# A change to a kernel

A Trainium2 kernel in Tile. Each change is traced through the code before it is run; then its result is given, and at the end why.

## The inputs

From the reference program:

~~~python
kernel_name = 'mk_conv_preact_d2_conv_nhwc96_29db72'
~~~

The reference program's inputs, by name, type and shape:

~~~text
x: float32 [1, 64, 64, 96]
L0_conv_in_proj_w: float32 [96, 384]
L0_conv_conv_w: float32 [192, 1, 3, 3]
L0_conv_conv_b: float32 [192]
L0_conv_x_proj_w: float32 [192, 38]
L0_conv_dt_proj_w: float32 [6, 192]
L0_conv_dt_proj_b: float32 [192]
L0_conv_A_log: float32 [192, 16]
L0_conv_D_skip: float32 [192]
L0_conv_out_proj_w: float32 [192, 96]
L0_conv_ln_g: float32 [192]
L0_conv_ln_b: float32 [192]
L1_conv_W_in: float32 [384, 96]
L1_conv_conv_w: float32 [192, 3]
L1_conv_conv_b: float32 [192]
L1_conv_W_x: float32 [38, 192]
L1_conv_W_dt: float32 [192, 6]
L1_conv_b_dt: float32 [192]
L1_conv_A_log: float32 [192, 16]
L1_conv_D: float32 [192]
L1_conv_W_out: float32 [96, 192]
~~~

## The kernel

This version passes the check below. Parts that the changes do not touch are left out, as marked.

~~~python
import itertools
from contextlib import ExitStack
import numpy as np
import concourse.bass as bass
import concourse.tile as tile
from concourse import mybir
from concourse._compat import with_exitstack
from concourse.masks import make_identity
F32 = mybir.dt.float32
BF16 = mybir.dt.bfloat16
AF = mybir.ActivationFunctionType
ALU = mybir.AluOpType
PSUM = bass.MemoryType.PSUM
DRAM = bass.MemoryType.DRAM
H = W = 64
L = H * W
C = 96
DI = 192
NS = 16
R = 6
E = R + 2 * NS
P = 128
HALF = DI - P
GRP = 3
NB = 512
NCH = L // NB
CH = 1024
NSC = L // CH
# ... lines 29 to 34 left out
CW = CH + NB
B_ROWS, DT_ROW, C_ROW = 96, 96, 96 + R
ROWS = C_ROW + NS
CB, DTB, DSK, LNG, LNB, ALOG = 0, 2, 4, 6, 8, 10
NVEC = ALOG + NS + NS // 2
# ... lines 40 to 42 left out
    at = (nodes + 1) / 2
# ... lines 44 to 50 left out
DIRS = 4
WT = 192
WIN = WCLASS[0][2]
# ... lines 54 to 57 left out
    at = (nodes + 1) / 2
# ... lines 59 to 66 left out
def free(ap, *dims, at=0):
    return bass.AP(ap.tensor, ap.offset + at, [list(ap.ap[0]), *(list(d) for d in dims)])
def window_classes(t):
    found, at = [], 0
# ... lines 71 to 76 left out
    part, (step, n) = ap.ap
    return bass.AP(ap.tensor, ap.offset + (n - 1) * step, [list(part), [-step, n]])
def group_norm_scale(nc, sb, ps, grp, stats, name):
    mv = sb.tile([C, 2], F32, name=f"mv_{name}")
    nc.vector.bn_aggr(mv, stats)
    mean, dev, rstd = (sb.tile([C, 1], F32, name=f"{x}_{name}") for x in ("mean", "dev", "rstd"))
# ... lines 83 to 88 left out
    nc.tensor.matmul(p1, grp, dev, start=True, stop=True)
# ... lines 90 to 99 left out
    lay = {}
# ... lines 101 to 105 left out
        lay[key] = [
            sb.tile([P, n], F32, name=f"{key}0_{name}"),
            sb.tile([HALF, n], F32, name=f"{key}1_{name}"),
        ]
# ... lines 110 to 112 left out
def load_layer1(nc, sb, vec, w_z, w_x, dt_w, w_out):
    lay = {}
    lay["vec"] = sb.tile([P, NVEC], F32, name="vec_1")
# ... lines 116 to 122 left out
    for t in range(2):
        raw = sb.tile([P, E], F32, name=f"w_x_raw{t}")
        w_o = sb.tile([P, C], F32, name=f"w_out{t}_1")
        for to, src in ((raw, w_x), (w_o, w_out)):
# ... lines 127 to 133 left out
        for copy in range(3):
# ... lines 135 to 143 left out
def conv_in(nc, lay, u, sb, ps, w_in, conv_w, taps, shifted, dbl, name):
    wi = sb.tile([C, 2 * P], F32, name=f"wi_{name}")
    nc.sync.dma_start(wi, w_in)
    cw = sb.tile([C, taps, 2 * P], F32, name=f"cw_{name}")
# ... lines 148 to 153 left out
    for c in range(NCH):
        col = bass.ts(c, NB)
        for t in range(2):
            pc = ps.tile([P, NB], F32, tag="conv", bufs=3, name=f"pc_{name}_{c}_{t}")
# ... lines 158 to 165 left out
        pd = ps.tile([E, NB], F32, tag="dbl", bufs=2, name=f"pd_{name}_{c}")
        over_inner(nc, pd, lay["w_x"], u[:, 0, col], u[0:HALF, 1, col])
        nc.vector.tensor_copy(dbl[:, col], pd)
def make_dt(nc, tc, lay, t, dt, dbl_dram, name):
    bias = lay["vec"][:, DTB + t : DTB + t + 1]
    with tc.tile_pool(name=f"dt_{name}", bufs=2) as sb, tc.tile_pool(
        name=f"dtp_{name}", bufs=2, space=PSUM
    ) as ps:
        for c in range(NCH):
# ... lines 175 to 177 left out
            pv = ps.tile([P, NB], F32, tag="pv", name=f"pv_{name}_{c}")
# ... lines 179 to 191 left out
        row = dbl_dram[first + n : first + n + 1, bass.ts(c, CH)]
# ... lines 193 to 202 left out
            cc.append(pools["C"].tile([P, CH], F32, tag="C", name=f"C_{tag}_{c}"))
# ... lines 204 to 206 left out
        for gi, (backward, cum) in enumerate(gates):
# ... lines 208 to 236 left out
def layer0_front(nc, tc, out, keep, k, x, xT_dram, name):
# ... lines 238 to 240 left out
    with tc.tile_pool(name=f"front{name}", bufs=1) as sb, tc.tile_pool(
        name=f"frontp{name}", bufs=1, space=PSUM
    ) as ps:
# ... lines 244 to 252 left out
        stats = sb.tile([C, NCH, nc.vector.BN_STATS_DIM], F32, name=f"stats0{name}")
        for c in range(NCH):
            pt = ps.tile([C, NB], F32, tag="tr", bufs=2, name=f"pt{name}_{c}")
            for j in range(NB // P):
                nc.tensor.transpose(pt[:, bass.ts(j, P)], xt[:, c * (NB // P) + j, :], k["ident"])
# ... lines 258 to 261 left out
        rows = NB // W
        for c in range(NCH):
            nc.vector.tensor_scalar(
                pad[:, 1 + c * rows : 1 + (c + 1) * rows, 1 : W + 1],
                xT[:, bass.ts(c, NB)].rearrange("p (h w) -> p h w", w=W),
                mean0, rstd0, ALU.subtract, ALU.mult,
# ... lines 268 to 271 left out
def tap_weights(nc, sb, w_in, conv_w, taps, name):
    wi = sb.tile([C, 2 * P], F32, name=f"wi_{name}")
    nc.sync.dma_start(wi, w_in)
    cw = sb.tile([C, taps, 2 * P], F32, name=f"cw_{name}")
    nc.scalar.dma_start(
        cw.rearrange("p k d -> p (k d)"),
        conv_w.rearrange("o k d -> o (k d)").to_broadcast([C, taps * 2 * P]),
    )
    for j in range(taps):
        nc.vector.tensor_mul(cw[:, j, :], cw[:, j, :], wi)
    return cw
class Ordered:
    def __init__(self, of, tc, last=None):
        self.of, self.tc, self.engine, self.last = of, tc, last is not None, last or {}
    def __getattr__(self, name):
# ... lines 287 to 293 left out
        def call(*args, **kw):
            ins = it(*args, **kw)
# ... lines 296 to 305 left out
class Layer0:
    def __init__(self, nc, tc, k, lay, x, w_in, conv_w, w_out, x1, stats, dram, flag):
        self.raw, self.tc, self.nc = nc, tc, Ordered(nc, tc)
        self.k, self.lay, self.x, self.x1, self.stats = k, lay, x, x1, stats
        self.w_in, self.conv_w, self.w_out, self.dram, self.flag = w_in, conv_w, w_out, dram, flag
    def half(self, hf):
        return slice(hf * HALF, (hf + 1) * HALF)
    def load_x(self, sb):
        n = L // P
        self.xt = sb.tile([P, 2 * CW], F32, tag="wda_0", name="xt").rearrange(
            "p (n c) -> p n c", c=C
        )
        rows = self.x.rearrange("(p c) d -> p c d", c=n)
        for q in range(4):
            part = slice(q * n // 4, (q + 1) * n // 4)
            (self.nc.scalar if q % 2 else self.nc.sync).dma_start(self.xt[:, part, :], rows[:, part, :])
    def load_taps(self, sb):
        nc = self.nc
        self.wi = sb.tile([C, 2 * P], F32, name="wi_0")
        nc.sync.dma_start(self.wi, self.w_in)
        self.cw = sb.tile([C, 9, 2 * P], F32, name="cw_0")
        nc.scalar.dma_start(
            self.cw.rearrange("p k d -> p (k d)"),
            self.conv_w.rearrange("o k d -> o (k d)").to_broadcast([C, 9 * 2 * P]),
        )
    def load_later(self, res, sb):
        nc = self.nc
        self.taps = sb.tile([P, 9], F32, name="taps_0")
        nc.sync.dma_start(self.taps, self.conv_w[0, :, P : 2 * P].rearrange("k d -> d k"))
        self.w_o = res.tile([P, 2, P], F32, name="w_o_0")
        nc.gpsimd.memset(self.w_o, 0.0)
        nc.sync.dma_start(self.w_o[:, 0, 0:C], self.w_out[0:P])
        for hf in range(2):
            nc.sync.dma_start(self.w_o[self.half(hf), 1, 0:C], self.w_out[P:DI])
    def front(self, sb, ps):
        nc, k, x1 = self.nc, self.k, self.x1
        n = L // P
        stats = sb.tile([C, NCH, nc.vector.BN_STATS_DIM], F32, name="stats0")
        for b in range(NCH):
            pt = ps.tile([C, NB // P, P], F32, tag="tr", bufs=4, name=f"pt_{b}")
            for j in range(NB // P):
                nc.tensor.transpose(pt[:, j, :], self.xt[:, b * (NB // P) + j, :], k["ident"])
            nc.vector.bn_stats(stats[:, b, :], pt.rearrange("c j p -> c (j p)"))
            nc.scalar.copy(
                free(x1, (n, P), (1, NB // P), at=b * (NB // P)),
                free(pt, (1, P), (P, NB // P)),
            )
        mean, rstd = group_norm_scale(nc, sb, ps, k["grp"], stats, "0")
        shift = sb.tile([C, 1], F32, name="shift0")
        nc.vector.scalar_tensor_tensor(shift, mean, -1.0, rstd, ALU.mult, ALU.mult)
        side = WT // H
        for s in range(2):
            nc.vector.tensor_scalar(
                free(self.edge, (H + 2, side + 1), (1, H), at=(s * (side + 2) + 1 - s) * (H + 2) + 1),
                free(x1, (1, side + 1), (W, H), at=s * (W - side - 1)),
                mean, rstd, ALU.subtract, ALU.mult,
            )
        rows = NB // W
        for c in (0, NCH - 1, *range(1, NCH - 1)):
            to = self.pad[:, 1 + c * rows : 1 + (c + 1) * rows, 1 : W + 1]
            of = x1[:, bass.ts(c, NB)].rearrange("p (h w) -> p h w", w=W)
            if c in (NCH - 1, 3, 5):
                nc.scalar.activation(to, of, AF.Identity, scale=rstd, bias=shift)
            else:
                nc.vector.tensor_scalar(to, of, mean, rstd, ALU.subtract, ALU.mult)
    def window_inputs(self, sb, ps):
        nc, lay, side = self.nc, self.lay, WT // H
        n = (side + 2) * (W + 2)
        work = sb.tile([P, 2 * CW], F32, tag="wg_0", name="window_work")
        xw, acc = work[:, 0 : 4 * n], work[:, 4 * n : 4 * n + DIRS * WT]
        for cols in range(2):
            px = ps.tile([P, 2, NB], F32, tag="px", name=f"pxw_{cols}")
            for i, first in enumerate((0, side)):
                lines = (side, 2)[i]
                of = (
                    free(self.edge, (H + 2, lines), (n, 2), (1, H + 2), at=first * (H + 2)) if cols
# ... lines 382 to 387 left out
                nc.tensor.matmul(
                    px[:, i, 0:width], self.wi[:, P : 2 * P], of, start=True, stop=True
                )
                at = 2 * (cols * n + first * (W + 2))
                to, of = xw[:, at : at + width], px[:, i, 0:width]
                if i:
                    nc.vector.tensor_copy(to, of)
                else:
                    nc.scalar.copy(to, of)
        for j in range(9):
            for cols in range(2):
                dy, dx = (j % 3, j // 3) if cols else (j // 3, j % 3)
                of = free(
                    xw, (W + 2, 2 * side), (1, W), at=2 * cols * n + 2 * dy * (W + 2) + dx
                )
                to = acc[:, 2 * cols * WT : 2 * (cols + 1) * WT].rearrange("p (h w) -> p h w", w=W)
                if j == 0:
                    nc.vector.tensor_scalar(
                        to, of, self.taps[:, 0:1], lay["vec"][:, CB + 1 : CB + 2],
                        ALU.mult, ALU.add,
# ... lines 408 to 412 left out
        for cols in range(2):
            pw = ps.tile([P, 2, side, H], F32, tag="conv", bufs=3, name=f"pw_{cols}")
# ... lines 415 to 432 left out
        for cols in range(2):
# ... lines 434 to 439 left out
        for back in range(2):
# ... lines 441 to 445 left out
    def conv(self, ps):
        nc, rows, side = self.nc, NB // W, WT // H
        made = []
        def evict():
            to, of = made.pop(0)
            nc.scalar.activation(to, of, AF.Identity, bias=self.lay["vec"][:, CB : CB + 1])
            self.convolved += 1
        for c in range(NCH):
            lo, hi = side if c == 0 else 0, rows - side if c == NCH - 1 else rows
            pc = ps.tile([P, NB], F32, tag="conv", bufs=3, name=f"pc_{c}")
# ... lines 456 to 466 left out
            to = c % 2 * NB
            made.append((self.v[:, c // 2, to + lo * W : to + hi * W], at))
# ... lines 469 to 471 left out
    def depthwise(self, sb, ps):
        nc, rows = self.nc, NB // W
        n = (rows + 2) // 2 * (W + 2)
        def project(c):
            px = ps.tile([P, 2, NB], F32, tag="px", name=f"px_{c}")
            for i in range(2):
                for hf in range(2):
                    at = ((2 * c + hf) * rows + i * (rows + 2) // 2) * (W + 2)
                    nc.tensor.matmul(
                        px[self.half(hf), i, 0:n], self.wi[:, P : P + HALF],
                        free(self.pad, (1, n), at=at), start=True, stop=True,
                    )
            xz = sb.tile([P, rows + 2, W + 2], F32, tag="xz", bufs=2, name=f"xz_{c}")
            nc.scalar.copy(free(xz, (n, 2), (1, n)), free(px, (NB, 2), (1, n)))
            return xz
        xz = [project(0), project(1)]
        for c in range(NSC):
            out = self.v[:, c, CH:CW].rearrange("p (h w) -> p h w", w=W)
            for j in range(9):
                at = xz[c][:, j // 3 : j // 3 + rows, j % 3 : j % 3 + W]
                if j == 0:
                    nc.vector.tensor_scalar(
                        out, at, self.taps[:, 0:1], self.lay["vec"][:, CB + 1 : CB + 2],
                        ALU.mult, ALU.add,
                    )
                else:
                    nc.vector.scalar_tensor_tensor(
                        out, at, self.taps[:, j : j + 1], out, ALU.mult, ALU.add
# ... lines 500 to 503 left out
            if c + 2 < NSC:
                xz.append(project(c + 2))
    def finish(self):
        self.convolved = self.tapped = self.finished = 0
        self.gates_done = False
        for c in range(NSC):
            while not (self.gates_done and self.convolved >= 2 * c + 2 and self.tapped > c):
                yield
            self.finish_chunk(c)
            self.finished = c + 1
            yield
    def finish_chunk(self, c):
        nc, d4, rows = self.nc, self.k["d4"], WT
        lo, hi = rows if c == 0 else 0, CH - rows if c == NSC - 1 else CH
        v = self.v[:, c, :]
        if hi == CH:
            nc.scalar.activation(v[:, lo:CW], v[:, lo:CW], AF.Silu)
        else:
            nc.scalar.activation(v[:, lo:hi], v[:, lo:hi], AF.Silu)
            nc.scalar.activation(v[:, CH:CW], v[:, CH:CW], AF.Silu)
        nc.scalar.activation(v[:, lo:hi], v[:, lo:hi], AF.Copy, scale=d4[:, 0:1])
        nc.gpsimd.tensor_scalar(v[:, CH:CW], v[:, CH:CW], d4[:, 1:2], None, ALU.mult)
    def windows(self, sb, ps):
        nc, k, lay, uw = self.nc, self.k, self.lay, self.uw
        dblw_dram = self.dram.tile([E, DIRS, WT], F32, name="dblw_dram")
        classes = [window_classes(t) for t in range(2)]
        n_cols = [n for _, n in classes]
# ... lines 531 to 537 stand in the diff
                    start=(t == 0), stop=(t == 1),
                )
            nc.scalar.copy(dblw[:, 2 * h : 2 * h + 2, :], pd)
        nc.sync.dma_start(dblw_dram, dblw)
        yield
        e, dt, acc, cum = ([None, None] for _ in range(4))
        for t in range(2):
            pv = ps.tile([P, 2, NB], F32, tag="pv", name=f"pvw_{t}")
            for h in range(2):
                nc.tensor.matmul(
                    free(pv, (WIN, 2), (1, WIN), at=h * NB), lay["dt_w"][:, t, :],
                    dblw[0:R, 2 * h : 2 * h + 2, 0:WIN], start=True, stop=True,
                )
            e[t], dt[t] = (sb.tile([P, DIRS, WIN], F32, name=f"w{n}_{t}") for n in ("e", "dt"))
            halves = (2 * WIN, 2), (1, 2 * WIN)
            of = free(pv, (NB, 2), (1, 2 * WIN))
            bias = lay["vec"][:, DTB + t : DTB + t + 1]
            nc.scalar.activation(free(e[t], *halves), of, AF.Abs, bias=bias)
            nc.scalar.activation(free(dt[t], *halves), of, AF.Relu, bias=bias)
            for part in range(2):
                found = classes[t][0]
# ... lines 559 to 568 left out
        def load(key, t):
            flat[key, t] = sb.tile(
                [P, n_cols[t]], F32, name=f"w{key}_{t}"
            )
            share = P // (1 + t)
            for i in range(1 + t):
                nc.sync.dma_start(
                    flat[key, t][i * share : (i + 1) * share, :],
                    rows_dram["BC".index(key), i : i + 1, 0 : n_cols[t]].to_broadcast(
                        [share, n_cols[t]]
# ... lines 579 to 583 left out
        for t in range(2):
            nc.scalar.activation(e[t], e[t], AF.Exp, scale=-1.0)
# ... lines 586 to 588 left out
        for i, (_, b) in enumerate(LOG1P_Q):
            for t in range(2):
                q = sb.tile([P, DIRS, WIN], F32, tag="wq", bufs=2, name=f"wq_{t}_{i}")
                nc.scalar.activation(q, e[t], AF.Square, bias=k["quad"][:, i : i + 1])
                nc.vector.scalar_tensor_tensor(acc[t], q, b, last[t], ALU.add, ALU.mult)
                last[t] = acc[t]
            yield
        for t in range(2):
            nc.vector.scalar_tensor_tensor(dt[t], acc[t], LOG1P_S, dt[t], ALU.mult, ALU.add)
        yield
        for t in (1, 0):
            w = uw[:, t, :, 0:WIN]
            nc.vector.tensor_mul(w, dt[t], w)
            cum[t] = sb.tile([P, DIRS, WIN], F32, tag=f"we_{t}", name=f"wcum_{t}")
            nc.vector.tensor_tensor_scan(
                free(cum[t], (1, DIRS * WIN)), free(k["within"], (1, DIRS * WIN)),
                free(dt[t], (1, DIRS * WIN)), 0.0, ALU.mult, ALU.add,
# ... lines 606 to 611 left out
        for func in (AF.Exp, AF.Sigmoid):
            for t in (1, 0):
                for first, n, steps, at in classes[t][0]:
                    for i in range(n):
# ... lines 616 to 618 left out
                        if func == AF.Exp:
                            nc.scalar.activation(
                                free(da[t], *dims, at=at_i), dt[t][:, :, 0:steps], func, scale=a
                            )
                        else:
                            nc.scalar.activation(
                                free(g[t], *dims, at=at_i), cum[t][:, :, 0:steps], func,
                                scale=a, bias=k["gate_bias"],
# ... lines 627 to 632 left out
                if func == AF.Exp:
                    for first, n, steps, at in classes[t][0]:
# ... lines 635 to 637 left out
                        nc.gpsimd.tensor_tensor(
                            some, some, free(uw[:, t], (0, n), (WT, DIRS), (1, steps)), ALU.mult
# ... lines 640 to 642 left out
        for t in (1, 0):
            found, n_col = classes[t]
            decay, gate = da[t][:, 0:n_col], g[t][:, 0:n_col]
            nc.vector.tensor_mul(gate, gate, flat["B", t])
            yield
            h = flat["B", t]
            nc.vector.tensor_tensor_scan(h, decay, gate, 0.0, ALU.mult, ALU.add)
            yield
            yield
            nc.vector.tensor_mul(gate, h, flat["C", t])
# ... lines 653 to 655 left out
            y = sb.tile([P, DIRS, WT], F32, name="wy_0")
            nc.gpsimd.memset(y, 0.0)
            for ci, (first, n, steps, at) in enumerate(found):
# ... lines 659 to 663 left out
                nc.vector.tensor_reduce(
                    free(total, (1, DIRS * steps)),
                    free(g[t], (1, DIRS * steps), (DIRS * steps, n), at=at),
                    mybir.AxisListType.X, ALU.add,
                )
                nc.vector.tensor_add(part, part, total)
        while self.finished < NSC:
            yield
        self.add_window0(y)
        y1 = ps.tile([P, 2, NB], F32, tag="pv", name="wy_1")
        for h in range(2):
            nc.tensor.matmul(
                y1[:, h, 0 : 2 * WT], self.zero, uw[:, 0, 2 * h : 2 * h + 2, :],
                start=True, stop=False,
            )
            for first, n, steps, at in classes[1][0]:
                for i in range(n):
                    nc.tensor.matmul(
                        free(y1, (WT, 2), (1, steps), at=h * NB), k["fold"][1],
                        free(
                            g[1], (steps, 2), (1, steps), at=at + (i * DIRS + 2 * h) * steps
                        ),
# ... lines 686 to 692 stand in the diff
        worst = []
        for t in range(2):
            n = NS // (1 + t)
            ends = sb.tile([P, n, DIRS], F32, name=f"ends_{t}")
            for first, m, steps, _ in self.classes[t][0]:
                nc.vector.tensor_tensor(
                    ends[:, first : first + m, :],
                    free(lay["A"], (1, m), (0, DIRS), at=A_COL[t] + first),
                    free(self.cum[t], (0, m), (WIN, DIRS), at=steps - 1), ALU.mult,
                )
            worst.append(sb.tile([P, 1], F32, name=f"worst_{t}"))
            nc.vector.tensor_reduce(
# ... lines 705 to 712 stand in the diff
    def add_window0(self, y):
        for d in range(DIRS):
            s = -1 if d % 2 else 1
            if d < 2:
                at = self.v[:, NSC - 1 if d else 0, :]
                to = free(at, (s, WT), at=CH - 1 if d else 0)
                src = free(y, (1, WT), at=d * WT)
            else:
                dims = (CW, NSC), (W, CH // W), (s, WT // H)
                to = free(self.v, *dims, at=W - 1 if d % 2 else 0)
                back = H - 1 if d % 2 else 0
                src = free(
                    y, (s * CH // W, NSC), (s, CH // W), (H, WT // H), at=d * WT + back
                )
            self.nc.vector.tensor_add(to, to, src)
    def add_window1(self, y):
        for d in range(DIRS):
            s = -1 if d % 2 else 1
            if d < 2:
                half = self.half(d)
                to = free(
                    self.v[half, NSC - 1 if d else 0, :], (s, WT), at=CW - 1 if d else CH
                )
                self.nc.vector.tensor_add(to, to, free(y[half], (1, WT), at=d // 2 * NB + d % 2 * WT))
                continue
            for hf in range(2):
                half = self.half(hf)
                dims = (CW, NSC), (W, NB // W), (s, WT // H)
                to = free(self.v[half], *dims, at=CH + (W - 1 if d % 2 else 0))
                first = hf * NB // W
                src = free(
                    y[half], (s * CH // W, NSC), (s, NB // W), (H, WT // H),
                    at=d // 2 * NB + d % 2 * WT + (H - 1 - first if d % 2 else first),
                )
                self.nc.vector.tensor_add(to, to, src)
    def sz(self, c):
        return self.z_tiles[c // 2][:, c % 2 * CW : (c % 2 + 1) * CW]
    def project_z(self, c, ps):
        nc, rows, w_z = self.nc, NB // W, self.lay["w_z"]
        for part in range(3):
            pz = ps.tile([P, NB], F32, tag="conv", bufs=3, name=f"pz0_{c}_{part}")
            for hf in (part,) if part < 2 else range(2):
                at = (2 * c + hf) * rows
                xn = self.pad[:, 1 + at : 1 + at + rows, 1 : W + 1]
                if part < 2:
                    nc.tensor.matmul(pz, w_z[:, 0, :], xn, start=True, stop=True)
                else:
                    nc.tensor.matmul(
# ... lines 761 to 854 stand in the diff
            with tc.tile_pool(name="front0", bufs=1) as fr, tc.tile_pool(
                name="front0p", bufs=1, space=PSUM
            ) as ps:
                load = load(nc)
                next(load)
                self.load_x(win)
                self.load_taps(sb)
                next(load)
# ... lines 863 to 871 stand in the diff
                    nc.gpsimd.tensor_tensor(
                        at, at, free(self.wi, (0, n), (1, 2 * P)), ALU.mult
                    )
# ... lines 875 to 900 stand in the diff
    with tc.tile_pool(name="a", bufs=1) as sb, tc.tile_pool(name="ap", bufs=1, space=PSUM) as ps:
        pad, norm = layer0_front(nc, tc, sb, keep, k, x, xT_dram, "g")
        rows = NB // W
        dbl = sb.tile([E, L], F32, name="dbl0")
        conv_in(
            nc, lay, u, sb, ps, w_in, conv_w, 9,
            lambda c, k: pad[:, c * rows + k // 3 : (c + 1) * rows + k // 3, k % 3 : k % 3 + W],
            dbl, "0",
        )
        nc.sync.dma_start(dbl_rows, dbl)
        dblc = sb.tile([E, L], F32, name="dblc")
        nc.vector.tensor_copy(
            dblc.rearrange("p (w h) -> p w h", h=H), dbl.rearrange("p (h w) -> p w h", w=W)
        )
        nc.scalar.dma_start(dbl_cols, dblc)
    for t in range(2):
        with tc.tile_pool(name=f"seq{t}", bufs=5) as seq:
            def seq_tile(name):
                return seq.tile([P, L], F32, tag="seq", name=f"{name}_{t}")
            def cumulate(dt, name):
                cf, cb = seq_tile(f"cf{name}"), seq_tile(f"cb{name}")
                one = k["ones"][:, 0:1].to_broadcast([P, L])
                nc.vector.tensor_tensor_scan(cf, one, dt, 0.0, ALU.mult, ALU.add)
                nc.vector.tensor_tensor_scan(
                    reverse(cb), one, reverse(dt), 0.0, ALU.mult, ALU.add
# ... lines 926 to 932 left out
            with ExitStack() as st:
                pools = {
                    k: st.enter_context(tc.tile_pool(name=f"{k}_{t}", bufs=n))
                    for k, n in (("B", 4), ("C", 4), ("dA", 4), ("g", 1), ("h", 2))
                }
                yp = st.enter_context(tc.tile_pool(name=f"y_{t}", bufs=1, space=PSUM))
                y = yp.tile([P, L], F32, tag="y", name=f"yr_{t}")
                scan_tile(nc, lay, t, dt, w, gates, dbl_rows, k["fold"], k["gate_bias"], y, pools, f"r{t}")
                dtc, wc = seq_tile("dtc"), seq_tile("wc")
                for to, of in ((dtc, dt), (wc, w)):
                    nc.scalar.copy(
                        to.rearrange("p (w h) -> p w h", h=H), of.rearrange("p (h w) -> p w h", w=W)
                    )
                for c in range(NCH):
                    col = bass.ts(c, NB)
                    nc.vector.scalar_tensor_tensor(
                        u[:, t, col], u[:, t, col], k["d4"][:, t : t + 1], y[:, col], ALU.mult, ALU.add
# ... lines 950 to 952 left out
                scan_tile(nc, lay, t, dtc, wc, gates, dbl_cols, k["fold"], k["gate_bias"], y, pools, f"c{t}")
# ... lines 954 to 960 left out
def layer0_out(nc, tc, k, lay, u, mean0, rstd0, xT_dram, x1, stats):
    with tc.tile_pool(name="e", bufs=2) as sb, tc.tile_pool(name="ep", bufs=2, space=PSUM) as ps:
        gsc = [lay["vec"][:, LNG + t : LNG + t + 1] for t in range(2)]
        bsc = [lay["vec"][:, LNB + t : LNB + t + 1] for t in range(2)]
        mones = k["mones"]
        for c in range(NCH):
            col = bass.ts(c, NB)
            pm = ps.tile([P, NB], F32, tag="pm", name=f"pm_{c}")
            over_inner(nc, pm, mones, u[:, 0, col], u[0:HALF, 1, col])
            sq = sb.tile([P, 2, NB], F32, tag="sq", name=f"sq_{c}")
# ... lines 971 to 982 left out
        for c in range(NCH):
# ... lines 984 to 988 left out
            for t in range(2):
                pz = ps.tile([P, NB], F32, tag="pz", name=f"pz0_{c}_{t}")
                nc.tensor.matmul(pz, lay["w_z"][:, t, :], xn, start=True, stop=True)
                sz = sb.tile([P, NB], F32, tag="sz", name=f"sz0_{c}_{t}")
# ... lines 993 to 996 left out
            po = ps.tile([C, NB], F32, tag="po", name=f"po0_{c}")
# ... lines 998 to 1000 left out
class Layer1:
    def __init__(self, nc, tc, st, k, lay, w_in, conv_w, x1, stats, bc_dram, out, g):
        self.k, self.lay, self.x1, self.bc_dram, self.out = k, lay, x1, bc_dram, out
        self.g = g
        self.pools = {
            n: st.enter_context(tc.tile_pool(name=f"{n}_1{g}", bufs=b))
# ... lines 1007 to 1013 left out
        cw = tap_weights(nc, fix, w_in, conv_w, 3, f"1{g}")
        self.cw = cw
        with tc.tile_pool(name=f"gn1{g}", bufs=1, space=PSUM) as ps:
            self.mean, self.rstd = group_norm_scale(nc, fix, ps, k["grp"], stats, f"1{g}")
        self.shift = fix.tile([C, 1], F32, name=f"shift1{g}")
# ... lines 1019 to 1027 left out
        for n, b in (("f", 2), ("y0", 1), ("y1", 1), ("misc", 1)):
            self.pools[n] = st.enter_context(
                tc.tile_pool(name=f"{n}_1{g}", bufs=b, space=PSUM)
            )
        self.nc = Ordered(nc, tc)
    def tile(self, pool, shape, name, dtype=F32):
        return self.pools[pool].tile(shape, dtype, tag=name, name=f"{name}{self.g}_{self.at}")
    def misc(self, c, shape, name):
        return self.pools["misc"].tile(shape, F32, tag="misc", name=f"{name}{self.g}_{c}")
# ... lines 1037 to 1040 left out
    def vec(self, col, q):
# ... lines 1042 to 1044 left out
        for i, (args, kw) in enumerate(matmuls):
# ... lines 1046 to 1064 left out
    def dt_taps(self, dbl):
        rows = slice(DT_ROW, DT_ROW + R)
        return [(self.lay["dt_w"][rows].rearrange("r t p -> r (t p)"), dbl[rows, :])]
    def front_xn(self, c):
        self.at = c
        self.chunks[c]["xn"] = xn = self.tile("xn", [C, CH + 2], "xn")
        self.nc.scalar.activation(
            xn, self.x1[:, c * CH - 2 : (c + 1) * CH], AF.Identity,
            scale=self.rstd, bias=self.shift,
        )
    def front_u(self, c):
        of, self.at = self.chunks[c], c
# ... lines 1077 to 1083 left out
    def front_z(self, c):
        of, self.at = self.chunks[c], c
        of["sz"] = sz = self.tile("uz", [P, CW], "sz")
# ... lines 1087 to 1093 left out
    def project(self, c, hf, ps):
        w_x, u, half = self.lay["w_x"], self.chunks[c]["u"], self.half1(hf)
# ... lines 1096 to 1100 left out
        col = slice(c * CH + hf * NB, c * CH + (hf + 1) * NB)
        for part, row in ((1, C_ROW), (0, 0)):
# ... lines 1103 to 1106 left out
        of = self.chunks[c]
        self.at = c
        of["dbl"] = dbl = self.tile("dbl", [ROWS, CH], "dbl")
        for hf in range(2):
# ... lines 1111 to 1115 left out
        nc, of = self.nc, self.chunks[c]
        self.at = c
# ... lines 1118 to 1125 left out
        of = self.chunks[c]
        for col in cols:
# ... lines 1128 to 1131 left out
        of = self.chunks[c]
        for col in cols:
# ... lines 1134 to 1138 left out
        nc, of = self.nc, self.chunks[c]
        e, dt, acc = of["e"], of["dt"], of["acc"]
        for col in cols:
# ... lines 1142 to 1151 left out
        for col in cols:
# ... lines 1153 to 1162 left out
        of = self.chunks[c]
# ... lines 1164 to 1166 left out
        for col in cols:
            engine.tensor_mul(of["w"][:, col], of["dt"][:, col], of["u"][:, col])
    def front_dup(self, c):
        of = self.chunks[c]
        self.at = c
# ... lines 1172 to 1181 left out
        of = self.chunks[c]
        return of[name][:, 0:CH] if i < NS else of["dup"][name]
    def front_b(self, c, halves=False):
        nc, of = self.nc, self.chunks[c]
        dbl = of["dbl"]
        self.at = c
# ... lines 1188 to 1190 left out
        copy = nc.gpsimd.tensor_copy if halves else nc.scalar.copy
        for col in (self.part(0), self.part(1)) if halves else (slice(0, CH),):
# ... lines 1193 to 1204 left out
        self.at, of = s, self.units[s]
        c, i = divmod(s, UNIT)
        for part, name in enumerate("BC"):
# ... lines 1208 to 1213 left out
        self.at = s
# ... lines 1215 to 1220 left out
    def spread(self, s):
        self.at = s
        c, i = divmod(s, UNIT)
        self.units[s]["f"] = f = self.tile("f", [P, CH], "f")
        for hf in range(2):
            self.nc.tensor.matmul(
                f[:, self.part(hf)], self.k["pick"][:, i, :],
                self.chunks[c]["B"][:, self.part(hf)], start=True, stop=True,
            )
    def scan(self, s):
        self.at, of = s, self.units[s]
# ... lines 1232 to 1239 left out
        of = self.units[s]
# ... lines 1241 to 1246 left out
        of = self.units[s]
        self.nc.gpsimd.tensor_mul(of["C"], of["C"], of["h"])
    def skip(self, c, q):
        of, self.at = self.chunks[c], c
# ... lines 1251 to 1261 left out
        of = self.chunks[c]
        for hf in range(2):
# ... lines 1264 to 1275 left out
    def gate(self, c, t):
        of, col = self.chunks[c], (slice(0, CH), slice(CH, CW))[t]
        self.at = c
        if t == 0:
            of["v"] = self.tile("v", [P, CW], "v")
        self.nc.vector.tensor_mul(of["v"][:, col], of[f"y{t}"], of["sz"][:, col])
    def out_products(self, c, hf, po):
        v, w_out, half = self.chunks[c]["v"], self.lay["w_out"], self.half1(hf)
        cols = slice(c * CH + hf * NB, c * CH + (hf + 1) * NB)
# ... lines 1285 to 1291 left out
    def turn(self, oc, pt):
        for j in range(NB // P):
            self.nc.tensor.transpose(
                pt[:, j, :], oc[:, j * P : (j + 1) * P], self.k["ident"][0:C, 0:C]
            )
    def write(self, c, hf, ob):
        cols = slice(c * CH + hf * NB, c * CH + (hf + 1) * NB)
        self.nc.sync.dma_start(self.out[cols].rearrange("(k p) d -> p k d", p=P), ob)
    def back(self, c):
        for hf in range(2):
# ... lines 1302 to 1315 left out
        self.at = "end"
        at = self.tile("y0", [P, 2, NB], "y0")
        po = [at[0:C, hf] for hf in range(2)]
        products = [self.out_products(c, hf, po[hf]) for hf in range(2)]
        for part in products:
# ... lines 1321 to 1324 left out
        for part in products:
# ... lines 1326 to 1328 left out
        at = self.tile("f", [P, 2, NB], "f")
        copies = nc.scalar.copy, nc.vector.tensor_copy
        for hf in range(2):
# ... lines 1332 to 1334 left out
        for hf in range(2):
# ... lines 1336 to 1343 left out
        nc, of = self.nc, self.chunks[0]
        self.at = 0
# ... lines 1346 to 1356 left out
        self.at = 0
# ... lines 1358 to 1369 left out
        pd = bank("f", [ROWS, 2, NB], "pd")
        pv = bank("y0", [P, 2, NB], "pv")
# ... lines 1372 to 1419 left out
        for _ in self.softplus(0, tile0, False):
# ... lines 1421 to 1424 left out
        self.at = 0
        sz = of["sz"] = self.tile("uz", [P, CW], "sz")
# ... lines 1427 to 1429 left out
        for at, name in ((c + 1, "u"), (c, "sz")):
# ... lines 1431 to 1436 left out
        more = c + 1 < NSC
# ... lines 1438 to 1465 left out
        wait = lambda n: itertools.repeat(None, n)
# ... lines 1467 to 1513 left out
        for _ in end:
# ... lines 1515 to 1522 left out
):
    nc = tc.nc
    const = ctx.enter_context(tc.tile_pool(name="const", bufs=1))
    dram = ctx.enter_context(tc.tile_pool(name="dram", bufs=1, space=DRAM))
    k = {}
    k["ident"] = ident = const.tile([P, P], F32, name="ident")
    make_identity(nc, ident)
    both = const.tile([P, P], F32, name="both")
# ... lines 1531 to 1541 left out
    k["ones"] = const.tile([P, 1], F32, name="ones")
    nc.gpsimd.memset(k["ones"], 1.0)
    mones = const.tile([P, P], F32, name="mones")
# ... lines 1545 to 1548 left out
    k["ln_eps"] = const.tile([P, 1], F32, name="ln_eps")
    nc.gpsimd.memset(k["ln_eps"], LN_EPS)
    k["quad"] = const.tile([P, len(LOG1P_Q)], F32, name="quad")
    for i, (a, _) in enumerate(LOG1P_Q):
        nc.gpsimd.memset(k["quad"][:, i : i + 1], a)
    k["root"] = const.tile([P, 1], F32, name="root")
# ... lines 1555 to 1559 left out
        lay0["vec"] = const.tile([P, NVEC], F32, name="vec_0")
# ... lines 1561 to 1586 left out
    flag = const.tile([1, 1], mybir.dt.int32, name="flag")
    flag_dram = dram.tile([1, 1], mybir.dt.int32, name="flag_dram")
    def run(general):
        g = "g" if general else ""
        with tc.tile_pool(name=f"one{g}", bufs=1) as one:
# ... lines 1592 to 1594 left out
                with tc.tile_pool(name="res", bufs=1) as res:
# ... lines 1596 to 1613 left out
    columns = [_tiles(v).reshape(2, P).T for v in (conv_b, dt_b, d, g, b)]
    low, high = a_log[P:, : NS // 2], a_log[P:, NS // 2 :]
    return np.concatenate([*columns, a_log[:P], np.concatenate([low, high])], axis=1)
def kernel(**inputs):
# ... lines 1618 to 1649 left out
    args.append(nc.dram_tensor("out_0", (L, C), F32, kind="ExternalOutput").ap())
# ... lines 1651 to 1654 left out
~~~

## The check

Each version is built for the chip and then run in the instruction-level simulator with its race detector on. The run must end, and the outputs must be finite and agree with the reference within bounds. A version can fail by a data race, a semaphore race, a deadlock, NaN or inf, wrong values, a read of memory that it has not written, or a refusal by the build. The simulator fills memory that was never written with NaN and refuses most reads of bytes that still belong to an earlier tile. Tile gives a tile its slot at its first write; tiles of one tag take their slots in the order in which the code first writes them, while other ready work may be reordered; a deadlock over slots is found when the kernel is built.

## Change 1, to the kernel above

~~~diff
--- before.py
+++ after.py
@@ -531,7 +531,9 @@
         rows_dram = self.dram.tile([2, 2, n_cols[0]], F32, name="rows_dram")
         dblw = sb.tile([E, DIRS, WT], F32, name="dblw")
         for h in range(2):
-            pd = ps.tile([E, 2, WT], F32, tag="wp", name=f"pdw_{h}")
+            pd = free(
+                ps.tile([P, NB], F32, tag="wp", name=f"pdw_{h}")[0:E, :], (WT, 2), (1, WT)
+            )
             for t in range(2):
                 nc.tensor.matmul(
                     pd, lay["w_x"][t], uw[0 : P if t == 0 else HALF, t, 2 * h : 2 * h + 2, :],
@@ -686,7 +688,7 @@
                         start=False, stop=(first + i == NS // 2 - 1),
                     )
         self.add_window1(y1)
-        self.cum, self.classes = cum, classes
+        self.cum, self.classes, self.held = cum, classes, n_cols[0]
         self.z_tiles = [sb.tile([P, 2 * CW], F32, tag=f"w{n}_0", name=f"sz_{n}") for n in ("da", "g")]
     def check(self, sb, ps):
         nc, k, lay = self.nc, self.k, self.lay
@@ -705,8 +707,9 @@
                 worst[t], free(ends, (1, n * DIRS)), mybir.AxisListType.X, ALU.max
             )
         nc.vector.tensor_max(worst[1], worst[1], worst[0])
-        pf = ps.tile([1, P], F32, tag="rows", name="pflag")
+        pf = ps.tile([P, NB], F32, tag="conv", bufs=3, name="pflag")[0:1, 0:P]
         nc.tensor.transpose(pf, worst[1], k["ident"])
+        yield
         most = sb.tile([1, 1], F32, name="most")
         nc.vector.tensor_reduce(most, pf, mybir.AxisListType.X, ALU.max)
         nc.vector.tensor_scalar(self.flag, most, GONE, None, ALU.is_gt)
@@ -761,94 +764,134 @@
                         pz[self.half(hf), :], w_z[:, 1, 0:HALF], xn, start=True, stop=True
                     )
             nc.scalar.activation(self.sz(c)[:, part * NB : (part + 1) * NB], pz, AF.Silu)
-    def mean_rows(self, tiles, name):
-        nc, mones = self.nc, self.k["mones"][0]
-        rows = self.rows.tile([P, NB], F32, tag="rows", name=name)
-        for t in range(2):
-            for b in range(4):
-                hf = b % 2
-                part, col = (slice(0, P), hf * NB) if t == 0 else (self.half(hf), CH)
-                nc.tensor.matmul(
-                    rows[32 * b : 32 * b + 32, :], mones[part, 0:32],
-                    tiles[b // 2][part, col : col + NB], start=(t == 0), stop=(t == 1),
-                )
-        return rows
-    def spread(self, rows, c, name):
-        nc, sel = self.nc, self.sel
-        bc = self.bc.tile([P, 3, NB], F32, tag="bc", name=name)
-        for t in range(2):
-            for hf in range(2):
-                to, m = (bc[:, hf, :], P) if t == 0 else (bc[self.half(hf), 2, :], HALF)
-                nc.tensor.matmul(
-                    to, sel[:, c % 2 * 2 + hf, 0:m], rows, start=True, stop=True
-                )
-        return bc.rearrange("p b n -> p (b n)")
-    def tile(self, shape, name, c, bufs=2):
-        return self.sb.tile(shape, F32, tag=name, bufs=bufs, name=f"{name}0_{c}")
-    def out(self, c):
-        for hf in range(2):
-            self.out_half(c, hf)
-    def out_half(self, c, hf):
-        nc, v = self.nc, self.v[:, c, :]
-        cols = slice(c * CH + hf * NB, c * CH + (hf + 1) * NB)
-        po = self.po.tile([P, NB], F32, tag="po", name=f"po0_{c}_{hf}")
-        nc.tensor.matmul(
-            po, self.w_o[:, 0, :], v[:, hf * NB : (hf + 1) * NB], start=True, stop=False
+    def blocks(self, ap, s):
+        return free(ap, (NB, 3), (1, NB // 2), at=s * NB // 2)
+    def turn(self, k):
+        nc, (c, s) = self.nc, divmod(k, 2)
+        pt = self.ps.tile([P, 2, NB], F32, tag=("px", "pv")[k % 2], name=f"ptok_{k}")
+        self.tok[k] = [pt[:, i, h * DI : (h + 1) * DI] for i in range(2) for h in range(2)]
+        for i in range(2):
+            at = (2 * s + i) * P
+            for h in range(2):
+                nc.tensor.transpose(
+                    pt[:, i, 2 * h * P : (2 * h + 1) * P],
+                    self.v[:, c, h * NB + at : h * NB + at + P], self.k["ident"],
+                )
+            nc.tensor.transpose(
+                pt[:, i, P : 2 * P], self.v[:, c, CH + at : CH + at + P], self.k["ident"]
+            )
+    def moments(self, k):
+        nc = self.nc
+        stats, mv = (
+            self.small[:, k % 2, at : at + 4 * n].rearrange("p (b n) -> p b n", n=n)
+            for at, n in ((0, 6), (24, 2))
         )
-        half = self.half(hf)
-        nc.tensor.matmul(po, self.w_o[half, 1, :], v[half, CH:CW], start=False, stop=True)
-        nc.vector.tensor_add(self.x1[:, cols], po[0:C, :], self.x1[:, cols])
-        nc.vector.bn_stats(self.stats[:, 2 * c + hf, :], self.x1[:, cols])
-    def center(self, c):
-        bc = self.spread(self.mean[c // 2], c, f"bm_{c}")
-        self.nc.vector.tensor_sub(self.v[:, c, :], self.v[:, c, :], bc)
-        self.sq[c] = self.tile([P, CW], "sq", c)
-        self.nc.scalar.activation(self.sq[c], self.v[:, c, :], AF.Square)
-    def deviation(self, pair):
-        rows = self.mean_rows([self.sq[2 * pair], self.sq[2 * pair + 1]], f"pq_{pair}")
-        self.rstd[pair] = dev = self.tile([P, NB], "dev", pair)
-        self.nc.scalar.activation(dev, rows, AF.Sqrt, bias=self.k["ln_eps"])
-    def inverse(self, pair):
-        self.nc.vector.reciprocal(self.rstd[pair], self.rstd[pair])
-    def scale(self, c):
-        nc, vec = self.nc, self.lay["vec"]
-        bc = self.spread(self.rstd[c // 2], c, f"br_{c}")
-        parts = slice(0, CH), slice(CH, CW)
-        for t, col in enumerate(parts):
-            v = self.v[:, c, col]
-            nc.vector.scalar_tensor_tensor(
-                v, v, vec[:, LNG + t : LNG + t + 1], bc[:, col], ALU.mult, ALU.mult
-            )
-        for t, col in enumerate(parts):
-            v = self.v[:, c, col]
-            nc.vector.scalar_tensor_tensor(
-                v, v, vec[:, LNB + t : LNB + t + 1], self.sz(c)[:, col], ALU.add, ALU.mult
-            )
-    def norm_and_out(self):
-        self.mean, self.sq, self.rstd = {}, {}, {}
-        for pair in range(2):
-            rows = self.mean_rows([self.v[:, 2 * pair + i, :] for i in range(2)], f"pm_{pair}")
-            self.mean[pair] = self.tile([P, NB], "mean", pair)
-            self.nc.scalar.copy(self.mean[pair], rows)
-        for step, at in (
-            (self.center, 0), (self.center, 1), (self.center, 2), (self.deviation, 0),
-            (self.center, 3), (self.inverse, 0), (self.scale, 0), (self.scale, 1),
-            (self.deviation, 1), (self.inverse, 1), (self.out, 0), (self.scale, 2), (self.out, 1),
-            (self.scale, 3), (self.out, 2),
-        ):
-            step(at)
-        self.check(self.sb, self.rows)
-        self.out(3)
+        for b in range(4):
+            nc.vector.bn_stats(stats[:, b, :], self.tok[k][b])
+        for b in range(4):
+            nc.vector.bn_aggr(mv[:, b, :], stats[:, b, :])
+        self.rstd = self.small[:, k % 2, 32:36]
+        nc.scalar.activation(self.rstd, mv[:, :, 1], AF.Sqrt, bias=self.k["ln_eps"])
+        self.mean = mv[:, :, 0]
+    def inverse(self, k):
+        nc, self.shift = self.nc, self.small[:, k % 2, 36:40]
+        nc.vector.reciprocal(self.rstd, self.rstd)
+        nc.vector.scalar_tensor_tensor(
+            self.shift, self.mean, -1.0, self.rstd, ALU.mult, ALU.mult
+        )
+    def normalize(self, k):
+        for b in range(4):
+            self.nc.scalar.activation(
+                self.normed[k % 3][:, b * DI : (b + 1) * DI], self.tok[k][b], AF.Identity,
+                scale=self.rstd[:, b : b + 1], bias=self.shift[:, b : b + 1],
+            )
+    def turn_back(self, k):
+        nc, n = self.nc, self.normed[k % 3]
+        b0, b1 = (
+            self.ps.tile([P, NB], F32, tag="conv", bufs=3, name=f"pch{t}_{k}") for t in range(2)
+        )
+        for h in range(2):
+            for i in range(2):
+                at = (2 * h + i) * P
+                of = (2 * i + h) * DI + h * HALF
+                nc.tensor.transpose(b0[:, at : at + P], n[:, of : of + P], self.k["ident"])
+        for i in range(2):
+            nc.tensor.transpose(
+                b1[:, i * P : (i + 1) * P], n[:, 2 * i * DI + P : 2 * i * DI + 2 * P],
+                self.k["ident"],
+            )
+        self.back[k] = b0, b1
+    def affine(self, k):
+        nc, vec, (c, s) = self.nc, self.lay["vec"], divmod(k, 2)
+        to = self.blocks(self.v[:, c, :], s)
+        for t, of in enumerate(self.back.pop(k)):
+            n = 2 - t
+            nc.scalar.activation(
+                to[:, 2 * t : 2 + t, :],
+                of[:, 0 : n * NB // 2].rearrange("p (b n) -> p b n", b=n), AF.Identity,
+                scale=vec[:, LNG + t : LNG + t + 1], bias=vec[:, LNB + t : LNB + t + 1],
+            )
+    def gate(self, k):
+        c, s = divmod(k, 2)
+        v, z = self.blocks(self.v[:, c, :], s), self.blocks(self.sz(c), s)
+        (self.nc.gpsimd if k < 6 else self.nc.vector).tensor_mul(v, v, z)
+    def out(self, k):
+        nc, (c, s) = self.nc, divmod(k, 2)
+        v = self.v[:, c, :]
+        po = self.ps.tile([P, NB], F32, tag="wp", name=f"po0_{k}")
+        n, at = NB // 2, s * NB // 2
+        for h in range(2):
+            to, half = po[:, h * n : (h + 1) * n], self.half(h)
+            nc.tensor.matmul(
+                to, self.w_o[:, 0, :], v[:, h * NB + at : h * NB + at + n], start=True, stop=False
+            )
+            nc.tensor.matmul(
+                to, self.w_o[half, 1, :], v[half, CH + at : CH + at + n], start=False, stop=True
+            )
+        x = free(self.x1, (NB, 2), (1, n), at=c * CH + at)
+        nc.vector.tensor_add(x, po[0:C, :].rearrange("p (h n) -> p h n", h=2), x)
+        if s:
+            for h in range(2):
+                b = 2 * c + h
+                nc.vector.bn_stats(self.stats[:, b, :], self.x1[:, b * NB : (b + 1) * NB])
+    def norm_and_out(self, sb):
+        n = 2 * NSC
+        self.tok, self.back = {}, {}
+        self.small = sb.tile([P, 2, 40], F32, name="ln_small")
+        held = sb.tile([P, self.held], F32, tag="wB_0", name="normed")
+        self.normed = [
+            held[:, i * 4 * DI : (i + 1) * 4 * DI] for i in range(3)
+        ]
+        self.turn(0)
+        self.project_z(NSC - 1, self.ps)
+        self.nc.scalar.activation(self.k["root"], self.k["ones"], AF.Sqrt)
+        flag = self.check(sb, self.ps)
+        next(flag)
+        for k in range(n + 3):
+            if k + 1 < n:
+                self.turn(k + 1)
+            if 1 <= k <= n:
+                self.turn_back(k - 1)
+                self.affine(k - 1)
+            if k < n:
+                self.moments(k)
+            if 1 <= k <= n:
+                self.gate(k - 1)
+            if k == 0:
+                next(flag, None)
+            if k >= 2 and k - 2 < n:
+                self.out(k - 2)
+            if k < n:
+                self.inverse(k)
+                self.normalize(k)
     def run(self, load):
         nc, tc, side = self.nc, self.tc, WT // H
         with ExitStack() as st:
             res = st.enter_context(tc.tile_pool(name="l0", bufs=1))
             self.v = res.tile([P, NSC, CW], F32, name="v0")
-            self.sel = res.tile([P, 4, P], F32, name="sel")
             self.zero = res.tile([P, P], F32, name="zero")
-            cw = ExitStack()
             win = st.enter_context(tc.tile_pool(name="win", bufs=1))
-            sb = cw.enter_context(tc.tile_pool(name="conv0", bufs=1))
+            sb = st.enter_context(tc.tile_pool(name="conv0", bufs=1))
             self.pad = sb.tile([C, H + 2, W + 2], F32, name="pad")
             self.edge = sb.tile([C, 2, side + 2, H + 2], F32, name="edge")
             self.uw = sb.tile([P, 2, DIRS, WT], F32, name="uw")
@@ -863,9 +906,6 @@
                 nc.gpsimd.memset(self.pad, 0.0)
                 nc.gpsimd.memset(self.edge, 0.0)
                 nc.gpsimd.memset(self.zero, 0.0)
-                nc.gpsimd.memset(self.sel, 0.0)
-                for b in range(4):
-                    nc.gpsimd.memset(self.sel[32 * b : 32 * b + 1, b, :], 1.0)
                 for some in (slice(0, 5), slice(5, 9)):
                     n = some.stop - some.start
                     at = self.cw[:, some, :]
@@ -875,26 +915,17 @@
                 self.front(fr, ps)
                 self.load_later(res, sb)
                 next(load)
-            ps = cw.enter_context(tc.tile_pool(name="conv0p", bufs=1, space=PSUM))
+            ps = st.enter_context(tc.tile_pool(name="conv0p", bufs=1, space=PSUM))
             self.window_inputs(win, ps)
             next(load)
             work = self.windows(win, ps)
             steps = self.conv(ps), self.depthwise(sb, ps), work, self.finish()
             for _ in itertools.zip_longest(*steps):
                 next(work, None)
-            for c in range(NSC):
+            for c in range(NSC - 1):
                 self.project_z(c, ps)
-            nc.scalar.activation(self.k["root"], self.k["ones"], AF.Sqrt)
-            cw.close()
-            pools = [
-                st.enter_context(tc.tile_pool(name=n, bufs=b, **kw))
-                for n, b, kw in (
-                    ("ln", 1, {}), ("lnr", 1, {"space": PSUM}), ("lnb", 2, {"space": PSUM}),
-                    ("lno", 1, {"space": PSUM}),
-                )
-            ]
-            self.sb, self.rows, self.bc, self.po = pools
-            self.norm_and_out()
+            self.ps = ps
+            self.norm_and_out(win)
 def layer0_general(nc, tc, k, lay, x, w_in, conv_w, u, xT_dram, dram, keep):
     dbl_rows = dram.tile([E, L], F32, name="dbl_rows")
     dbl_cols = dram.tile([E, L], F32, name="dbl_cols")
~~~

### Trace

1. The diff, hunk by hunk.
 - `windows`: `pd` becomes a 384-column view of a [128,512] tile of PSUM tag `wp`.
 - `windows` end: stores `self.held = n_cols[0]`.
 - `check`: `pf` moves from tag `rows` to tag `conv`; a `yield` makes it a generator.
 - LayerNorm: the row-mean and `sel` helpers go. New are `blocks`, `turn`, `moments`, `inverse`, `normalize`, `turn_back`, `affine`, `gate` and a new `out`. They use PSUM tags `px`, `pv`, `conv`, `wp`, SBUF `ln_small` and tag `wB_0`.
 - `run`: `sel` and its memsets go; `conv0` and `conv0p` stay open; `project_z(3)` and the `root` activation move into `norm_and_out`.

2. `pd`: `(WT, 2), (1, WT)` on `[0:E, :]` has shape [38,2,192], contiguous, 1536 bytes in one 2 KiB bank. The matmuls and `scalar.copy(dblw[:, 2 * h : 2 * h + 2, :], pd)` see the same shape as before.

3. PSUM room. Visible tags of `conv0p`: `px` 2 banks, `pv` 2, `conv` 3, `wp` 1, which is 8. Does the new code add a ninth? `ptok` is [128,2,512] in `px` or `pv`, 2 banks each as already; `pch`, `pflag` and `po0` are one bank in existing tags. The old LayerNorm pools are gone. No growth.

4. SBUF room. The pools now overlap for longer, with `conv0` under the norm. Formerly `win` and `conv0` were already open together during the windows. New in `win`: `ln_small` 320 bytes, `ends_0` 16*4*4 = 256, `ends_1` 128, and `worst_0`, `worst_1`, `most` at 32 each after padding, 800 in total. `sel` returned 4*128*4 = 2048 bytes from `l0`. The peak falls.

5. `turn(0)`: c=0, s=0. For i=0, at=0. `pt[:, 0, 0:128]` gets channels 0..127 of tokens 0..127; `pt[:, 0, 256:384]` gets those of tokens 512..639. `pt[:, 0, 128:256]` gets the transpose of `v[:, 0, CH:CH+128]`: 128..191 is the upper 64 channels of the first half, 192..255 that of the second. Does `tok` cut match? h=0 takes 0:192, lower then upper. h=1 takes 192:384, upper then lower. Each is 192 channels of one token; the statistics ignore order. Columns 384..511 are unwritten and no `tok` slice reaches them. The middle trip k=3 has c=1, s=1, at=256 and 384; the last, k=7, has c=3, at=256 and 384, ending at CH+512 = CW. In bounds.

6. Are the several transposes into one bank harmful? The Trainium skill's PSUM page says clearing touches written-bits, not data, and that packed transposes are fine because nothing accumulates. Closed.

7. `moments`: `small` is [128,2,40]: stats 0..23, mv 24..31, rstd 32..35, shift 36..39. `stats[:, b, :]` is the six values of a `bn_stats` over 192 elements, and `bn_aggr` gives mean and variance in two. That `group_norm_scale` aggregates several such blocks while this call gives one is only a smaller count. The generator unpacks to exactly two views. The Sqrt activation reads `mv[:, :, 1]`, [128,4], with bias `ln_eps` [128,1], so it yields sqrt(var+eps); `inverse` takes its reciprocal and forms -mean*rstd. Slots alternate by k%2, and `self.rstd`, `self.mean`, `self.shift` are set and consumed inside the same k.

8. `normalize` fills `normed[k % 3]` columns b*192, four blocks, 768 floats, from `tok[k]` with b = 2i+h. ScalarE may read PSUM and write SBUF. `turn_back`: for h=0, `of` = 2i*192, the lower channels; for h=1, `of` = (2i+1)*192+64, also the lower channels. They land at (2h+i)*128. `b1` takes 2i*192+128 .. +256: the upper 64 of h=0, then the first 64 of block 2i+1, which are the upper channels of h=1. After transposition, partitions 0..63 are half 0 and 64..127 half 1, the layout of `v[:, c, CH:CW]`.

9. `affine`: `blocks` gives offsets 0, 512, 1024 plus s*256. t=0: `to[:, 0:2, :]` against 512 columns as 2 by 256. t=1: `to[:, 2:3, :]` against 256 as 1 by 256. Token h*512+s*256+i*128 meets column h*256+i*128. The result is n*g+b; `gate` multiplies by silu(z). The old code computed (v*g*rstd+b)*z, the same value. `gate` on GpSimd touches `v` and `z` in SBUF only, so the no-PSUM rule is kept.

10. `normed`: tag `wB_0`, shape [128, n_cols[0]], slices up to 3*768 = 2304. Is 2304 within n_cols[0]? `WCLASS` and the body of `window_classes` are left out, so this cannot be formed; it needs an average of 36 steps over 16 states and 4 directions. The printed lines show no contradiction. Is the slot free? `flat["B", 0]` is last read as `h` in `tensor_mul(gate, h, flat["C", t])` for t=0, traced before `norm_and_out`. The scan cannot be overtaken, as the slot's release depends on it. Every column that `turn_back` reads was written by `normalize` of the same k.

11. Slots, in code order. Before `turn(0)`, the last `px` tiles have been copied out. `turn(1)` takes `pv`, whose last holder `y1` was read by `add_window1`. `turn(2)` takes `px` after `normalize(0)`, which is traced at the end of trip 0. At trip k the PE needs `normalize(k-1)` for both `turn(k+1)` and `turn_back(k-1)`, already traced. No slot waits on a later reader.

12. `conv`: `project_z(3)` uses three, each drained by Silu. `pflag` is written by the first `next(flag)` and read after `moments(0)` by the second. Trip 0 has no other `conv` tile, since `turn_back` starts at k=1. Later each trip takes two of three, read at once by `affine`. Could the held flag block the PE? Its DVE reader waits only for the transpose that writes it and, in DVE order, for DVE statistics of `turn(0)`, already issued. No cycle. `next(flag, None)` absorbs the generator's end and the flag write executes.

13. Engine cycles at k=3: PE issues turn 4, turn_back 2, out 1. ScalarE issues affine 2, Sqrt 3, normalize 3. VectorE issues statistics 3, add 1, inverse 3. Sqrt 3 needs earlier statistics; inverse 3 needs Sqrt 3, and normalize 3 needs inverse 3. The add needs `gate(1)`, traced in trip 2. This proceeds even if `Ordered`, whose body is partly left out, fixes the whole order. In the drain, k=8 runs turn_back 7, gate 7, out 6; k=9 runs out 7; k=10 does nothing.

14. `out`: two groups share one bank, columns 0..255 and 256..511. The second `start=True` clears the bits of the bank, but the first group is already stopped, and data stays. Each group has K=128, then K=64 at partitions 0 or 64, with both operands there. `po[0:C, :]` as [96,2,256] meets `x` at c*1024+s*256 with step 512. `bn_stats` waits for s=1, when both 512-token blocks are complete; for c=3, b is 6 and 7. All eight `stats` entries are written.

15. `z` and lifetimes: `project_z(3)` reads `pad`, still open in `conv0`, and writes `z_tiles[1][:, CW:2*CW]` before `gate(6)`. `check` reads `cum`, still in `win`. `affine(k-1)` writes blocks that `turn(k-1)` already read and that other `turn` calls avoid. The removed names `self.sb`, `self.rows`, `self.sel` have no reader in the printed new code.

16. Weighing: layout, statistics, accumulation, slots and space all close. The riskiest access is the 2304-column use of `held`, whose bound depends on a left-out constant; its slot handover closes at `tensor_mul(gate, h, flat["C", t])`. No fault is found in the printed lines, so the forecast is a pass, with the remaining doubt on n_cols[0].

Verdict before the run: it passes the check (chance of passing: 83 in 100).

### Result

The version failed with a data race.

~~~text
PsumBankConflict: PSUM bank conflict (core 0): PE WRITE(po0_0_871) and the earlier PE WRITE(po0_0_871) both use PSUM bank 5, partitions 0-31, and nothing orders them: the earlier instruction is PE instruction #225 and engine PE is only synchronized with PE instructions through #211. PSUM collision: two Tensor Engine matmuls from different row tiles (stationary operands at SBUF partitions 0 and 64, tiling mode 64x128) write the same PSUM bank quadrant (partitions 0-127 and 0-127) without ordering. The PE array runs different row tiles of one tiling mode concurrently; on trn2 this is NRT error 1004 (PSUM_COLLISION) at 4 or more fp32 columns per matmul and silently wrong sums at 1-2 columns.
Prior Instruction I-873 :  PE Matmult wait:S[DMAHW1_49]>=32 out=[dt.float32@po0_0_871_set:[[512, 128], [1, 256]]] in=[dt.float32@v0_102_set+1024:[[6144, 64], [1, 256]], dt.float32@w_o_0_227_set+128:[[256, 64], [1, 128]]] start_tensor_calc=False stop_tensor_calc=True tile_size=(64, 128) tile_position=(0, 0) 
Current Instruction I-875 :  PE Matmult wait:S[DMAHW2_49]>=32 out=[dt.float32@po0_0_871_set+256:[[512, 128], [1, 256]]] in=[dt.float32@v0_102_set+394240:[[6144, 64], [1, 256]], dt.float32@w_o_0_227_set+16512:[[256, 64], [1, 128]]] start_tensor_calc=False stop_tensor_calc=True tile_size=(64, 128) tile_position=(64, 0)  update:S[PE_49]++1
~~~

## Trying a fix

The message pairs I-873 and I-875, two writes to po0_0, bank 5. In `out`, the `stop=True` matmul of h=0 takes `self.w_o[half, 1, :]` and `v` at partitions 0-63, tile position (0, 0), and writes columns 0-255. That of h=1 takes partitions 64-127, position (64, 0), and writes columns 256-511. Both cover output partitions 0-127. The K=128 matmul between them supplies no wait; PE is synchronized only through #211, while the earlier write is #225. The single `po` for both halves set this off: the removed `out_half` had one tile per half. The repair here is to separate the row tiles. Evacuating each half before the next reuses the one `wp` bank, whereas a second live bank would exceed the eight. The new transposes contract over 128 partitions, so they lack this slip.

~~~diff
--- before.py
+++ after.py
@@ -839,8 +839,8 @@
         nc, (c, s) = self.nc, divmod(k, 2)
         v = self.v[:, c, :]
-        po = self.ps.tile([P, NB], F32, tag="wp", name=f"po0_{k}")
         n, at = NB // 2, s * NB // 2
         for h in range(2):
-            to, half = po[:, h * n : (h + 1) * n], self.half(h)
+            po = self.ps.tile([P, NB], F32, tag="wp", name=f"po0_{k}_{h}")
+            to, half = po[:, 0:n], self.half(h)
             nc.tensor.matmul(
                 to, self.w_o[:, 0, :], v[:, h * NB + at : h * NB + at + n], start=True, stop=False
@@ -849,6 +849,7 @@
                 to, self.w_o[half, 1, :], v[half, CH + at : CH + at + n], start=False, stop=True
             )
-        x = free(self.x1, (NB, 2), (1, n), at=c * CH + at)
-        nc.vector.tensor_add(x, po[0:C, :].rearrange("p (h n) -> p h n", h=2), x)
+            first = c * CH + h * NB + at
+            x = self.x1[:, first : first + n]
+            nc.vector.tensor_add(x, po[0:C, 0:n], x)
         if s:
             for h in range(2):
~~~

Tag `wp` has one slot, so the h=1 tile's first matmul waits for the add that read the h=0 tile, and that add waits for the row-0 matmul. The next `out` is separated likewise. PSUM stays at eight banks. Each add follows its own matmuls in the code, so no slot cycle arises, and `bn_stats` still follows both adds. The left risk is a later fault hidden by this one, chiefly in the use of `held` or the values. Chance of passing: 86 in 100.

The patched version passed the check.

The pass confirms that separate `po` tiles with an add between them close the conflict, and that `held` and the values hold in this check; the patched version was not run on a chip. It cures the fault. It gives up the single add per `out` and any overlap of the h=1 products with the h=0 add. "a second live bank would exceed the eight" is true only of an added slot: `turn_back` takes two of the three `conv` slots.

## Why change 1 failed

The Trainium skill's PSUM page gives the rule: different row tiles of one tiling mode may not write one bank × quadrant at once, disjoint columns included. Tile, for its part, gives two TensorE instructions queue order only. Before the change, the one-slot `po` tag made `tensor_add` read the first half before the second was written. On a chip, the page measured error 1004 for different row tiles of one tiling mode writing one bank × quadrant at 4 or more columns.

The trace in hindsight. Step 14 went wrong. It wrote "Each group has K=128, then K=64 at partitions 0 or 64, with both operands there" and had "two groups share one bank", then tested only the written-bits and the operand partitions. It never asked whether two row tiles may write one bank with queue order alone. The removed `out_half`, with its tile per half, was in the diff and was not compared on this point.

Step 16 then ranked `held` as riskiest and concluded "No fault is found"; the patched version passed with `held` untouched. Step 10's "The scan cannot be overtaken" stands, for the reason that it gives: ordering comes from slot release. Step 14's remark on written-bits stands, since the first group is complete before the second start.

To carry over. When a change merges outputs of K<128 matmuls into one PSUM tile, list each matmul's operand start partition: different row tiles of one tiling mode writing one bank and quadrant, even in disjoint columns, can collide unless something beyond queue order separates them.
